# A change to a kernel

A Trainium2 kernel in raw Bass. Each change is traced through the code before it is run; then its result is given, and at the end why.

## The inputs

From the reference program:

~~~python
kernel_name = 'mk_gps_d2_gnn_r16_2b2e33'
~~~

The reference program's inputs, by name, type and shape:

~~~text
x: float32 [3125, 256]
src: int32 [100000]
dst: int32 [100000]
edge_attr_64: float32 [100000, 64]
L0_gnn_Wq: float32 [256, 256]
L0_gnn_Wk: float32 [256, 256]
L0_gnn_Wv: float32 [256, 256]
L0_gnn_W1: float32 [64, 256]
L0_gnn_b1: float32 [256]
L0_gnn_W2: float32 [256, 8]
L0_gnn_b2: float32 [8]
L0_gnn_Wo: float32 [256, 256]
L0_gnn_bo: float32 [256]
L0_mix_w_qkv: float32 [256, 768]
L0_mix_b_qkv: float32 [768]
L0_mix_kln_g: float32 [32]
L0_mix_kln_b: float32 [32]
L0_mix_vln_g: float32 [32]
L0_mix_vln_b: float32 [32]
L0_mix_w1: float32 [256, 256]
L0_mix_b1: float32 [256]
L0_mix_w2: float32 [256, 256]
L0_mix_b2: float32 [256]
L0_ffn_gate_w: float32 [256, 8]
L0_ffn_gate_b: float32 [8]
L0_ffn_w1: float32 [8, 256, 1024]
L0_ffn_b1: float32 [8, 1024]
L0_ffn_w2: float32 [8, 1024, 256]
L0_ffn_b2: float32 [8, 256]
L1_gnn_W1: float32 [256, 256]
L1_gnn_W2: float32 [256, 256]
L1_gnn_b: float32 [256]
L1_mix_Wqkv: float32 [768, 256]
L1_mix_ln1_g: float32 [256]
L1_mix_ln1_b: float32 [256]
L1_mix_W1: float32 [256, 256]
L1_mix_b1: float32 [256]
L1_mix_W2: float32 [256, 256]
L1_mix_b2: float32 [256]
L1_mix_ln2_g: float32 [256]
L1_mix_ln2_b: float32 [256]
L1_ffn_attention_mask: float32 [8, 1, 1, 256]
L1_ffn_wr: float32 [256, 1]
L1_ffn_br: float32 [1]
L1_ffn_w1: float32 [256, 1024]
L1_ffn_b1: float32 [1024]
L1_ffn_w2: float32 [1024, 256]
L1_ffn_b2: float32 [256]
~~~

## The kernel

This version passes the check below. Parts that the changes do not touch are left out, as marked.

~~~python
from contextlib import ExitStack
import concourse.bass as bass
from concourse import mybir
F32 = mybir.dt.float32
BF16 = mybir.dt.bfloat16
I32 = mybir.dt.int32
U16 = mybir.dt.uint16
ALU = mybir.AluOpType
ACT = mybir.ActivationFunctionType
AX_X = mybir.AxisListType.X
N, E, D, H, FE = 3125, 100000, 256, 8, 64
HD = D // H
P = 128
RT = 125
NT = N // RT
EW = 128
# ... lines 17 to 19 left out
GT = 16
EG = ET // GT
WIDE = ((0, 112), (112, RT))
QT = 4
NQ = GT // QT
EP = 112
EK = ET // EP
KC = D // P
RW = D + H
PP, PK = 98, 8
# ... lines 30 to 41 left out
GR = GI * IR
GL = 9
# ... lines 44 to 48 left out
EXPERTS, FF = 8, 1024
CAP = -(-5 * N // (4 * EXPERTS))
CAPR = 500
FC = FF // P
TOPK = N // 2 - 1
UT = 4
# ... lines 55 to 64 left out
    def ps(name, cols=512):
        return ctx.enter_context(nc.psum_tensor(f"{s}_{name}", [P, cols], F32))
# ... lines 67 to 84 left out
def prepare(nc, K, I):
    ctx, sb, ps, sem = stage(nc, "prep")
    with ctx:
        W = PK * EW
# ... lines 89 to 92 left out
        first = sb("first", [PP, W])
# ... lines 94 to 157 left out
        def _(sp):
            sp.dma_start(dst_i[:], I["dst"].rearrange(e3, p=PP)).then_inc(dst_in, 16)
            for a, b in ((1, PP - 1), (PP - 1, PP)):
                sp.dma_start(prev_i[a:b, :], I["dst"][a * W - 1:b * W - 1].rearrange(e3, p=b - a)).then_inc(dst_in, 16)
            sp.dma_start(prev_i[0:1, 1:W], I["dst"][0:W - 1].rearrange(e3, p=1)).then_inc(dst_in, 16)
# ... lines 163 to 192 left out
        def _(pool):
            pool.memset(zero[:], 0.0).then_inc(zeroed, 1)
            pool.memset(zerof[:], 0.0).then_inc(zeroed, 1)
            pool.memset(K.ident[:], 0.0).then_inc(made, 1)
# ... lines 197 to 374 left out
class Norm:
    def __init__(self, K, sb, ps, sem):
        self.K = K
# ... lines 378 to 404 left out
    def act_deviations(self, act):
        act.wait_ge(self.eps_set, 1)
        act.wait_ge(self.step, 2 * NT)
        act.activation(self.dev[:], self.mv[:, :, 1], ACT.Sqrt, bias=self.eps[:]).then_inc(self.dev_ready, 1)
# ... lines 409 to 414 left out
    def act_tile(self, act, i, u, again, used):
# ... lines 416 to 418 left out
        act.activation(self.xt[u][:], self.psT[u % 2][:, 0:KC * RT].rearrange("p (c n) -> p c n", c=KC),
                       ACT.Copy).then_inc(self.xt_ready, 1)
# ... lines 421 to 447 left out
def node_tables(nc, K, I):
    ctx, sb, ps, sem = stage(nc, "tab")
    with ctx:
# ... lines 451 to 544 left out
        def _(pool):
# ... lines 546 to 554 left out
            bias = bm[:].rearrange("p t n -> p (t n)")
# ... lines 556 to 585 left out
            def place(g, i, u, again):
                pool.wait_ge(q_cut, i + 1)
                pool.wait_ge(q_placed, i + 1)
                pool.nop(nofuse=True)
# ... lines 590 to 637 left out
        def _(act):
            act.wait_ge(consts, 3)
            norm.act_deviations(act)
            def turn(g, i, u, again):
                norm.act_tile(act, i, u, again, m_done)
                act.activation(K.xt[:, :, bass.ds(i * RT, RT)],
                               norm.psT[u % 2][:, 0:KC * RT].rearrange("p (c n) -> p c n", c=KC), ACT.Copy).then_inc(xt_kept, 1)
            def queries(g, i, u, again):
# ... lines 646 to 648 left out
                act.activation(qcut[u][:, 0:D], psQ[0:RT, 0:D], ACT.Copy, scale=float(HD) ** -0.5).then_inc(q_high, 1)
            def middle(g, i, u, again):
                act.wait_ge(q_rest, i + 1)
                act.activation(qcut[u][:, D:2 * D], qres[RING[u]][:], ACT.Copy).then_inc(q_mid, 1)
            def keep(g, i, u, again):
# ... lines 654 to 656 left out
                act.activation(kvrow[RING[u]][:], psKV[0:RT, :], ACT.Copy).then_inc(kv_taken, 1)
# ... lines 658 to 662 left out
            def deviations(g, i, u, again):
# ... lines 664 to 666 left out
                act.activation(hdev[:], hvar[:], ACT.Sqrt, bias=eps[0:RT, :], scale=1.0 / HD).then_inc(hdev_ready, 1)
            staggered(act, (turn, 0), (queries, 1), (keep, 1), (deviations, 2), (squares, 1), (middle, 2))
        @block.tensor
        def _(pe):
            pe.wait_ge(w_in, W_IN)
            pe.wait_ge(consts, 4 + P // HD)
            pe.matmul(psS[:, 0:D], zero[:, 0:P], zero[:], start=True, stop=False, skip_group_check=True)
# ... lines 674 to 699 left out
            def accumulate(g, i, u, again):
                pe.wait_ge(kvn_ready, 2 * i + 2)
                for c in range(KC):
                    m = pe.matmul(psS[:, c * P:(c + 1) * P], kvn[RING[u]][:, c * P:(c + 1) * P],
                                  kvn[RING[u]][:, D + c * P:D + (c + 1) * P], start=False, stop=isinstance(i, int) and i == NT - 1,
                                  skip_group_check=True)
                m.then_inc(summed, 1)
            staggered(pe, (turn, 0), (products, 1), (accumulate, 4))
def wait(eng, sem, n):
    if not isinstance(n, int) or n > 0:
        eng.wait_ge(sem, n)
def there(x, n):
    return not isinstance(x, int) or x < n
def group_turns(eng, turn):
    last = (EG - 1) // 2
    turn(0)
    with eng.Fori(1, last - 1) as it:
        turn(it)
    turn(last - 1)
# ... lines 719 to 724 stand in the diff
        SW = 7 * H
        NW = 2
        w1 = sb("w1", [P, D])
        b1 = sb("b1", [P, KC])
        w2s = sb("w2s", [P, KC, SW])
        w2f = sb("w2f", [P, P])
        b2 = sb("b2", [P, 1])
        idx = [sb(f"idx{p}", [EW, GT], I32) for p in range(2)]
        kv = [sb(f"kv{p}", [EW, GT, 2 * D]) for p in range(2)]
        qw = sb("qw", [P, NW, QT, 3 * D], BF16)
        sgb = [sb(f"sgb{h}", [P, GT // 2 * EW], BF16) for h in range(2)]
        ef = [sb(f"ef{h}", [P, 4, EW]) for h in range(2)]
        neg = [sb(f"neg{p}", [P, EW + 1]) for p in range(2)]
        hid = sb("hid", [P, KC, 4, 2, EW])
        sc = sb("sc", [EW, GT * H])
        st = sb("st", [P, EW])
        fmx = sb("fmx", [P, EW])
        gmx = sb("gmx", [P, EW])
        ex = sb("ex", [P, EW])
        exg = sb("exg", [EW, GT * H])
        prod = sb("prod", [EW, QT, D])
        vals = [sb(f"vals{b}", [EW, QT, RW]) for b in range(2)]
        onehot = [sb(f"onehot{b}", [EW, QT, P]) for b in range(2)]
# ... lines 748 to 758 stand in the diff
        mb1 = sb("mb1", [P, KC])
        mw2 = sb("mw2", [P, KC, D])
        obias = sb("obias", [RT, 2, D])
        both = sb("both", [RT, D])
        mq = sb("mq", [P, KC, RT])
        mr = sb("mr", [P, KC, RT])
        warm = sb("warm", [P, 1])
        mh = mq
        w1_in = sem("w1_in")
# ... lines 768 to 772 left out
        rows_in = [[sem(f"rows_in{p}{q}", kept=K.kept) for q in range(NQ)] for p in range(2)]
# ... lines 774 to 778 left out
        hid_ready = sem("hid_ready")
        slots_ready = sem("slots_ready")
        q_done = sem("q_done")
        prod_ready = sem("prod_ready")
        sc_ready = sem("sc_ready")
        st_done = sem("st_done")
        st_ready = sem("st_ready")
# ... lines 786 to 792 left out
        hot_ready = sem("hot_ready")
        vals_ready = sem("vals_ready")
        exv_ready = sem("exv_ready")
        out_done = sem("out_done")
        row_ready = sem("row_ready")
# ... lines 798 to 808 left out
        AHEAD = NQ + 1
        NX = EG * NQ
        @block.sync
        def _(sp):
# ... lines 813 to 825 left out
            def load_segments(G, h):
                w = GT // 2 * EW
                sp.dma_start(sgb[h][:], K.seg_d[bass.ds((2 * G + h) * w, w)].unsqueeze(0).to_broadcast([P, w])
                             ).then_inc(sgb_in[h], 16)
            def load_neg(G, p):
                sp.dma_start(neg[p][:], K.neg_d[bass.ds(G * GT, GT), :].unsqueeze(1).to_broadcast([GT, H, EW + 1])
                             ).then_inc(neg_in[p], 16)
            def store(Q, b):
                at = ranks(Q, 1, 2)
                part = K.part_d[bass.ds(Q * QT * P, QT * P), :].rearrange("(t s) f -> s t f", s=P)
                sp.dma_start(part[0:QS], rows[b][0:QS].bitcast(I32)).then_inc(rows_out[b], 16)
                sp.dma_start(part[QS:P], rows[b][QS:P].bitcast(I32), cond=at[0] < NARROW).then_inc(rows_out[b], 16)
            for half in range(2):
                sp.dma_start(w1[half * FE:(half + 1) * FE, :], I["L0_gnn_W1"]).then_inc(w1_in, 16)
# ... lines 840 to 844 left out
            for c in range(KC):
                sp.dma_start(w2s[:, c, 3 * H:4 * H], I["L0_gnn_W2"][c * P:(c + 1) * P, :]).then_inc(w2_in, 16)
            sp.dma_start(w2f[:, 0:H], I["L0_gnn_W2"][0:P, :]).then_inc(w2_in, 16)
            sp.dma_start(b2[:], I["L0_gnn_b2"].rearrange("(h o) -> h o", o=1).unsqueeze(0).to_broadcast([GT, H, 1])
# ... lines 849 to 867 left out
            for X in range(NW, NW + AHEAD):
# ... lines 869 to 882 left out
            def turn(it):
                for p in group_parts(it):
                    G = 2 * it + p
                    if there(G + 2, EG):
                        wait(sp, gmx_ready, G + 1)
                        load_neg(G + 2, p)
                    for q in range(NQ):
                        Q = G * NQ + q
                        X = Q + AHEAD + NW
                        if there(X, NX):
                            sp.wait_ge(q_done, 2 * (Q + AHEAD + 1))
                            load_windows(X, (q + 1) % NW)
                        sp.wait_ge(row_ready, QT * (Q + 1))
# ... lines 896 to 906 left out
        def _(pool):
            pool.memset(w2s[:], 0.0).then_inc(w2_zeroed, 1)
            pool.memset(w2f[:], 0.0).then_inc(w2_zeroed, 1)
            pool.memset(qw[:], 0.0).then_inc(qw_zeroed, 1)
            def add_biases(it):
                if isinstance(it, int) and it == 0:
                    pool.wait_ge(obias_in, 32)
                    pool.tensor_tensor(both[:], obias[:, 0, :], obias[:, 1, :], ALU.add).then_inc(both_ready, 1)
                    pool.wait_ge(both_ready, 1)
                xi = K.x[:, bass.ds(it, 1), :].rearrange("p o d -> p (o d)")
                pool.tensor_tensor(xi, xi, both[:], ALU.add).then_inc(biased, 1)
            def turn(it):
                for p in group_parts(it):
                    G = 2 * it + p
                    if p == 1 or not there(G + 1, EG):
                        add_biases(it)
                    pool.wait_ge(idx_ready, G + 1)
                    for q in range(NQ):
                        wait(pool, vals_ready, (G - 2) * NQ + q + 1)
                        pool.nop(nofuse=True)
                        for t in range(q * QT, (q + 1) * QT):
                            pool.indirect_dma_start(kv[p][:, t, :], None, K.kv_d,
                                                    bass.IndirectOffsetOnAxis(ap=idx[p][:, t:t + 1], axis=0)
                                                    ).then_inc(rows_in[p][q], 16)
            group_turns(pool, turn)
        @block.vector
        def _(dve):
            def indices(G, p):
                dve.tensor_copy(idx[p][:], K.src_t[:, bass.ds(G * GT, GT)]).then_inc(idx_ready, 1)
            def slot_marks(X, s, g):
                h = s // 2
                wait(dve, q_done, 2 * (X - 1))
                dve.wait_ge(sgb_in[h], 16 * (g + 1))
                dve.tensor_tensor(slots[s % 2][:], sgb[h][:, (s % 2) * QT * EW:(s % 2 + 1) * QT * EW],
                                  K.rowb[:].to_broadcast([P, QT * EW]), ALU.is_equal).then_inc(slots_ready, 1)
            def products(X, pp, s, g, h):
# ... lines 943 to 945 left out
                wait(dve, sc_ready, X)
                dve.tensor_tensor(prod[:, 2 * h:2 * h + 2, :], ps_q[h][:].rearrange("e (t d) -> e t d", t=2),
                                  kv[pp][:, s * QT + 2 * h:s * QT + 2 * h + 2, 0:D], ALU.mult).then_inc(prod_ready, 1)
            def sums(X, s, G):
                dve.wait_ge(prod_ready, 2 * X + 2)
                if s == 0:
                    wait(dve, st_done, G)
                dve.tensor_reduce(sc[:, s * QT * H:(s + 1) * QT * H],
                                  prod[:].rearrange("e t (h d) -> e (t h) d", d=HD), AX_X, ALU.add).then_inc(sc_ready, 1)
            def forward_max(G, p, it):
                dve.wait_ge(st_ready, G + 1)
                dve.wait_ge(neg_in[p], 16 * (it + 1))
                wait(dve, max_kept, 2 * G)
                dve.tensor_tensor_scan(fmx[:], neg[p][:, 0:EW], st[:], -BIG, ALU.add, ALU.max).then_inc(fmx_ready, 1)
# ... lines 960 to 963 left out
            def less_max(G):
                dve.wait_ge(gmx_ready, G + 1)
                dve.tensor_tensor(st[:], st[:], gmx[:], ALU.subtract).then_inc(dif_ready, 1)
                dve.tensor_copy(K.mfirst[:, bass.ds(G, 1)], gmx[:, 0:1]).then_inc(max_kept, 1)
                dve.tensor_copy(K.mlast[:, bass.ds(G, 1)], fmx[:, EW - 1:EW]).then_inc(max_kept, 1)
            def mix_values(it):
                dve.wait_ge(mix_mm, 4 * it + 2)
                dve.tensor_tensor(mr[:], ps_m[:, 0:KC * RT].rearrange("p (c n) -> p c n", c=KC),
                                  K.xt[:, :, bass.ds(it * RT, RT)], ALU.add).then_inc(mix_dve, 1)
            def mix_add(it):
# ... lines 974 to 976 left out
                dve.tensor_tensor(xi, xi, ps_m[0:RT, 0:D].rearrange("p (o d) -> p o d", o=1), ALU.add).then_inc(mix_dve, 1)
# ... lines 978 to 981 left out
            for X in range(NQ):
# ... lines 983 to 985 left out
                if X == NQ - 1:
                    indices(2, 0)
                slot_marks(X + 2, (X + 2) % NQ, (X + 2) // NQ)
            forward_max(0, 0, 0)
            products(NQ, 1, 0, 0, 0)
            backward_max(0, 0)
            products(NQ, 1, 0, 0, 1)
            less_max(0)
            sums(NQ, 0, 1)
            def turn(it):
                for p in group_parts(it):
                    G = 2 * it + p
                    more = there(G + 1, EG)
                    for q in range(NQ):
                        Q = G * NQ + q
                        X = Q + AHEAD
                        s = (q + 1) % NQ
                        pp = p if q == NQ - 1 else 1 - p
                        gx = it + 1 if (q == NQ - 1 or p) else it
                        wait(dve, out_done, QT * (Q - 1))
                        dve.tensor_tensor(onehot[q % 2][:], K.col[:].unsqueeze(1).to_broadcast([EW, QT, P]),
                                          K.seg_t[:, bass.ds(Q * QT, QT)].unsqueeze(2).to_broadcast([EW, QT, P]),
                                          ALU.is_equal).then_inc(hot_ready, 1)
                        if q == 0:
                            dve.wait_ge(exg_ready, G + 1)
                        dve.tensor_tensor(vals[q % 2][:, :, 0:D].rearrange("e t (h d) -> e t h d", h=H),
                                          kv[p][:, q * QT:(q + 1) * QT, D:2 * D].rearrange("e t (h d) -> e t h d", h=H),
                                          exg[:, q * QT * H:(q + 1) * QT * H].rearrange("e (t h) -> e t h", t=QT)
                                          .unsqueeze(3).to_broadcast([EW, QT, H, HD]), ALU.mult).then_inc(vals_ready, 1)
                        if there(X + 1, NX):
                            slot_marks(X + 1, (q + 2) % NQ, G + 1 if q < NQ - 2 else G + 2)
                        scan = q == NQ - 1 and more
# ... lines 1018 to 1026 left out
                        if there(X, NX):
                            products(X, pp, s, gx, 0)
                            products(X, pp, s, gx, 1)
                            sums(X, s, G + 2 if q == NQ - 1 else G + 1)
# ... lines 1031 to 1034 left out
        @block.scalar
        def _(act):
            act.wait_ge(w1_in, W1_IN)
            def hidden(G, half, k):
                n = 4 * half + k
                c, par = k // 2, k % 2
                act.wait_ge(hid_done, 8 * G + n + 1)
                act.activation(hid[:, c, :, par, :], ps_h[n % 2][:].rearrange("p (b e) -> p b e", b=4),
                               ACT.Relu, bias=b1[:, c:c + 1]).then_inc(hid_ready, 1)
# ... lines 1044 to 1050 stand in the diff
                act.activation(ex[:], st[:], ACT.Exp).then_inc(ex_ready, 1)
            def turned_exponents(G):
                act.wait_ge(ex_turned, G + 1)
                wait(act, vals_ready, NQ * G)
                wait(act, exv_ready, NQ * G)
                act.activation(exg[:], ps_m[:, EC:EC + P], ACT.Copy).then_inc(exg_ready, 1)
            def denominators(Q, q, G):
                if q == 0:
                    act.wait_ge(exg_ready, G + 1)
                wait(act, out_done, QT * (Q - 1))
                act.activation(vals[q % 2][:, :, D:RW],
                               exg[:, q * QT * H:(q + 1) * QT * H].rearrange("e (t h) -> e t h", t=QT),
                               ACT.Copy).then_inc(exv_ready, 1)
            def mix_first(it):
                act.wait_ge(mix_in, MIX_IN)
                act.wait_ge(mix_mm, 4 * it + 1)
                for c in range(KC):
                    act.activation(mq[:, c, :], ps_m[:, c * RT:(c + 1) * RT], ACT.Identity, bias=mbq[:, c:c + 1]
                                   ).then_inc(mix_act, 1)
            def mix_second(it):
                act.wait_ge(mix_mm, 4 * it + 3)
                for c in range(KC):
                    act.activation(mh[:, c, :], ps_m[:, c * RT:(c + 1) * RT], ACT.Gelu, bias=mb1[:, c:c + 1]
                                   ).then_inc(mix_act, 1)
                act.activation(warm[:], mb1[:, 0:1], ACT.Exp)
            for half in range(2):
                for k in range(4):
                    hidden(0, half, k)
            act.wait_ge(w2_in, W2_IN)
            scores(0)
# ... lines 1081 to 1083 left out
            def turn(it):
                for p in group_parts(it):
                    G = 2 * it + p
                    more = there(G + 1, EG)
                    for q in range(NQ):
                        Q = G * NQ + q
                        if q < NQ - 1:
                            denominators(Q + 1, q + 1, G)
                        if q == NQ - 1 and more:
                            scores(G + 1)
                        if q == NQ - 1 and not more:
                            mix_second(it)
                        for t in range(QT):
                            if t % 2 == 0 and q < 2 and more:
                                hidden(G + 1, q, t)
                                hidden(G + 1, q, t + 1)
                            if t == 0 and q == 0:
                                if p == 0:
                                    mix_first(it)
                                else:
                                    mix_second(it)
# ... lines 1105 to 1111 stand in the diff
                        denominators((G + 1) * NQ, 0, G + 1)
            group_turns(act, turn)
        @block.tensor
        def _(pe):
            pe.wait_ge(w1_in, W1_IN)
            def hidden(G, half, k):
                n = 4 * half + k
                c, par = k // 2, k % 2
                if k == 0:
                    pe.wait_ge(ef_in[half], 16 * (G + 1))
                wait(pe, hid_ready, 8 * G + n - 1)
                pe.matmul(ps_h[n % 2][:], w1[par * FE:(par + 1) * FE, c * P:(c + 1) * P],
                          ef[half][par * FE:(par + 1) * FE, :, :].rearrange("p b e -> p (b e)"),
                          start=True, stop=True).then_inc(hid_done, 1)
            def scores(G, half):
# ... lines 1127 to 1144 stand in the diff
                for h in range(2):
                    wait(pe, prod_ready, 2 * X + h - 1)
                    for t in (2 * h, 2 * h + 1):
                        for k in range(3):
                            m = pe.matmul(ps_q[h][:, (t % 2) * D:(t % 2 + 1) * D], slots[s % 2][:, t * EW:(t + 1) * EW],
                                          qw[:, s % NW, t, k * D:(k + 1) * D], start=k == 0, stop=k == 2)
                    m.then_inc(q_done, 1)
            def turn_exponents(G):
                pe.wait_ge(ex_ready, G + 1)
                wait(pe, mix_dve, G)
                pe.transpose(ps_m[:, EC:EC + P], ex[:], K.ident[:]).then_inc(ex_turned, 1)
            def mix_query(it):
                pe.wait_ge(mix_in, MIX_IN)
                pe.wait_ge(exg_ready, 2 * it + 1)
                wait(pe, mix_dve, 2 * it)
                for co in range(KC):
                    for c in range(KC):
                        m = pe.matmul(ps_m[:, co * RT:(co + 1) * RT], mwq[:, c, co * P:(co + 1) * P],
                                      K.xt[:, c, bass.ds(it * RT, RT)], start=c == 0, stop=c == KC - 1)
                m.then_inc(mix_mm, 1)
            def mix_attend(it):
                pe.wait_ge(mix_act, 4 * it + 2)
                for c in range(KC):
                    m = pe.matmul(ps_m[:, c * RT:(c + 1) * RT], K.mkv[:, c, :], mq[:, c, :], start=True, stop=True)
                m.then_inc(mix_mm, 1)
            def mix_hidden(it, G):
                pe.wait_ge(exg_ready, G + 1)
                pe.wait_ge(mix_dve, 2 * it + 1)
                for co in range(KC):
                    for c in range(KC):
                        m = pe.matmul(ps_m[:, co * RT:(co + 1) * RT], mw1[:, c, co * P:(co + 1) * P],
                                      mr[:, c, :], start=c == 0, stop=c == KC - 1)
                m.then_inc(mix_mm, 1)
            def mix_out(it):
                pe.wait_ge(mix_act, 4 * it + 4)
                for c in range(KC):
                    m = pe.matmul(ps_m[0:RT, 0:D], mh[:, c, :], mw2[:, c, :], start=c == 0, stop=c == KC - 1)
                m.then_inc(mix_mm, 1)
            for half in range(2):
                for k in range(4):
                    hidden(0, half, k)
                pe.wait_ge(w2_in, W2_IN)
                scores(0, half)
            for X in range(NQ):
                queries(X, X, 0)
            query_scores(0)
            queries(NQ, 0, 1)
            turn_exponents(0)
            def turn(it):
                for p in group_parts(it):
                    G = 2 * it + p
                    more = there(G + 1, EG)
                    for q in range(NQ):
                        Q = G * NQ + q
                        X = Q + AHEAD
                        if more and q == 1:
                            scores(G + 1, 0)
                        if more and q == 2:
                            scores(G + 1, 1)
                        if more and q == 3:
                            query_scores(G + 1)
                        if q == 3 and not more:
                            mix_hidden(it, G)
                        if more and q < 2:
                            hidden(G + 1, q, 0)
                            hidden(G + 1, q, 1)
                        if there(X, NX):
                            queries(X, (q + 1) % NQ, G + 1 if q < NQ - 1 else G + 2)
                        if q == 0:
                            if p == 0:
                                mix_query(it)
                            else:
                                mix_hidden(it, G)
                        pe.wait_ge(hot_ready, Q + 1)
                        pe.wait_ge(vals_ready, Q + 1)
                        pe.wait_ge(exv_ready, Q + 1)
                        for t in range(QT):
                            if t == 2 and more and q < 2:
# ... lines 1223 to 1230 stand in the diff
                                mix_attend(it)
                            else:
                                mix_out(it)
                    if more:
                        turn_exponents(G + 1)
                    else:
                        mix_out(it)
            group_turns(pe, turn)
def same_owner(dve, K, drow, mask, made):
    for k in range(EK):
        dve.tensor_scalar(mask[:, k].rearrange("e c m -> e (c m)"), drow[:], K.dfirst[:, k:k + 1], None, ALU.is_equal).then_inc(made, 1)
def join_attention(nc, K, I):
    ctx, sb, ps, sem = stage(nc, "join")
    with ctx:
        first = sb("first", [H, ET])
# ... lines 1246 to 1258 left out
        edge0 = sb("edge0", [EP, EK, RW])
        JW = RW + H
# ... lines 1261 to 1269 left out
        base = sb("base", [EP, EK, RW])
        row = sb("row", [RT, NT, RW])
# ... lines 1272 to 1307 left out
        def _(sp):
# ... lines 1309 to 1315 left out
            for dst, src in ((first, K.mfirst_d), (last, K.mlast_d)):
                sp.dma_start(dst[:].rearrange("h (t g) -> h t g", t=GT), src.rearrange("(t h) g -> h t g", h=H)).then_inc(t_in, 16)
# ... lines 1318 to 1321 left out
        def _(pool):
            pool.memset(base[:], 0.0).then_inc(cleared, 1)
            pool.wait_ge(owned, 8)
            pool.nop(nofuse=True)
# ... lines 1326 to 1330 left out
            pool.nop(nofuse=True)
# ... lines 1332 to 1335 left out
            for k in range(EK):
                pool.wait_ge(base_ready, k + 1)
                pool.nop(nofuse=True)
# ... lines 1339 to 1342 left out
            pool.nop(nofuse=True)
# ... lines 1344 to 1347 left out
        def _(dve):
# ... lines 1349 to 1372 left out
            then(dve.tensor_copy(fmx[:].rearrange("h (g t) -> h t g", t=GT), first[:].rearrange("h (t g) -> h t g", t=GT)))
            then(dve.tensor_copy(bmx[:].rearrange("h (g t) -> h t g", t=GT), last[:].rearrange("h (t g) -> h t g", t=GT)))
            then(dve.tensor_copy(first[:], fmx[:]))
# ... lines 1376 to 1381 left out
            then(dve.tensor_tensor_scan(bmx[:, ::-1], bopen[:, ::-1], first[:, ::-1], -BIG, ALU.add, ALU.max))
# ... lines 1383 to 1400 left out
            for k in range(EK):
# ... lines 1402 to 1404 left out
                if k == 0:
                    dve.tensor_tensor(rhs[:, :, D:RW], edge0[:, :, D:RW], K.join[:, :, 0:H], ALU.mult).then_inc(rhs_ready, 1)
                    dve.tensor_copy(rhs[:, :, RW:JW], K.join[:, :, H:2 * H]).then_inc(rhs_ready, 1)
            dve.wait_ge(base_in, 16 * EK)
            for k in range(EK):
                dve.wait_ge(joined, k + 1)
                J = psS[k % 3][0:EP, :]
                dve.tensor_tensor(base[:, k, 0:D].rearrange("p (h d) -> p h d", h=H),
                                  base[:, k, 0:D].rearrange("p (h d) -> p h d", h=H),
                                  J[:, RW:JW].unsqueeze(2).to_broadcast([EP, H, HD]), ALU.mult).then_inc(scaled, 1)
                dve.tensor_tensor(base[:, k, D:RW], base[:, k, D:RW], J[:, RW:JW], ALU.mult).then_inc(scaled, 1)
                dve.wait_ge(scaled, 2 * k + 2)
                dve.tensor_tensor(base[:, k, :], base[:, k, :], J[:, 0:RW], ALU.add).then_inc(base_ready, 1)
            def mean(i):
# ... lines 1419 to 1421 left out
                dve.tensor_scalar(den[b][:], row[:, i, D:RW], 1e-30, None, ALU.max).then_inc(den_ready, 1)
# ... lines 1423 to 1440 left out
        def _(act):
# ... lines 1442 to 1444 left out
            for i in range(NT):
# ... lines 1446 to 1448 left out
                act.activation(outt[i % 2][:], psT[i % 2][:, 0:KC * RT].rearrange("p (c n) -> p c n", c=KC),
                               ACT.Copy).then_inc(outt_ready, 1)
# ... lines 1451 to 1486 left out
def route_experts(nc, K, I):
    ctx, sb, ps, sem = stage(nc, "route")
    with ctx:
# ... lines 1490 to 1547 left out
        W = EXPERTS * UN
# ... lines 1549 to 1650 left out
        def _(act):
            act.wait_ge(eps_set, 1)
            def deviations(g):
                own = slice(g * UN, (g + 1) * UN)
                act.wait_ge(moments, (g + 1) * UN)
                act.activation(dev[:, own], mv[:, own, 1], ACT.Sqrt, bias=eps[:]).then_inc(dev_ready, 1)
            deviations(0)
            deviations(1)
            for g in range(NG):
                for i in range(g * UN, (g + 1) * UN):
# ... lines 1661 to 1665 left out
                    act.activation(xt[i % UN][:], psT[i % 2][:, 0:KC * RT].rearrange("p (c n) -> p c n", c=KC),
                                   ACT.Copy).then_inc(xt_ready, 1)
# ... lines 1668 to 1670 left out
        def _(pe):
# ... lines 1672 to 1686 left out
            def count(g):
                pe.wait_ge(chosen, g + 1)
                fl = hote[:].rearrange(flat)
                pe.matmul(psB[0:RT, 0:W], K.ones[0:RT, 0:RT], fl, start=True, stop=True).then_inc(counted, 1)
                pe.matmul(psA[0:RT, 0:W], K.tri[0:RT, 0:RT], fl, start=True, stop=True).then_inc(counted, 1)
# ... lines 1692 to 1699 left out
class Items:
    def __init__(self, K, I, sb, sem):
        self.K, self.I = K, I
        W = PK * EW
# ... lines 1704 to 1726 left out
        K, e3 = self.K, "(p k) -> p k"
# ... lines 1728 to 1732 left out
        K = self.K
# ... lines 1734 to 1771 left out
        K = self.K
# ... lines 1773 to 1775 left out
        pool.nop(nofuse=True)
# ... lines 1777 to 1797 left out
class Degrees:
    CH, CT, HW = 7, 14, 32
    def __init__(self, K, sb, ps, sem):
        self.K = K
# ... lines 1802 to 1807 left out
        self.ps = ps("deg_ps")
# ... lines 1809 to 1830 left out
    def dve_keep(self, dve):
        ident, n = self.K.ident, 0
        dve.tensor_copy(self.pick[:], ident[:, 0:NT]).then_inc(self.parted, 1)
        for q in range(1, 4):
            n += 1
            dve.wait_ge(self.parted, n)
            dve.tensor_tensor(self.pick[:], self.pick[:], ident[:, self.HW * q:self.HW * q + NT], ALU.add).then_inc(self.parted, 1)
# ... lines 1838 to 1841 left out
    def pe_fold(self, pe):
        pe.wait_ge(self.parted, 5)
        pe.matmul(self.ps[0:RT, RT:RT + NT], self.part[:], self.pick[:], start=True, stop=True,
                  skip_group_check=True).then_inc(self.folded, 1)
class Final:
    def __init__(self, K, tiles, rt, out, sb, sem):
        self.K, self.tiles, self.rt, self.out = K, tiles, rt, out
# ... lines 1849 to 1855 left out
        self.row_ready = sem("end_row_ready")
# ... lines 1857 to 1863 left out
    def pool_rows(self, pool):
# ... lines 1865 to 1870 left out
        for Y in range(self.tiles):
            pool.wait_ge(self.row_ready, Y + 1)
# ... lines 1873 to 1876 left out
    def dve_row(self, dve, Y, y, bias, y_ready):
        dve.tensor_tensor(self.row[:, Y, :], y, bias[:, 0:D], ALU.add).then_inc(y_ready, 1)
        first = self.tiles - 2 * UT
# ... lines 1880 to 1885 left out
        for Z in range(3 * n, 3 * n + 3) if n < UT else (Y,):
            dve.wait_ge(y_ready, Z + 1)
            dve.scalar_tensor_tensor(out=self.row[:, Z, :], in0=self.row[:, Z, :], scalar=self.own[:, Z, D:D + 1],
                                     in1=self.own[:, Z, 0:D], op0=ALU.mult, op1=ALU.add).then_inc(self.row_ready, 1)
def networks(nc, K, I, s, units, rt, weights, bias1, bias2, func, src, dst, count=False, final=False):
    ctx, sb, ps, sem = stage(nc, s)
    MT = UT
    UR = MT * rt
    shared = not callable(weights)
    nb = 1 if shared else units
    with ctx:
# ... lines 1897 to 1901 left out
        b2 = sb("b2", [rt, nb * D])
        rows = [sb(f"rows{b}", [rt, MT, D]) for b in range(2)]
        rowt = [sb(f"rowt{b}", [P, KC, UR]) for b in range(2)]
        hid = sb("hid", [P, FC, UR])
# ... lines 1906 to 1919 left out
        hid_ready = sem("hid_ready")
# ... lines 1921 to 1937 left out
        def _(sp):
            def load_rows(e, p):
                sp.dma_start(rows[p][:], src[bass.ds(e * UR, UR), :].rearrange("(t p) d -> p t d", p=rt)).then_inc(rows_in[p], 16)
# ... lines 1941 to 1945 left out
            sp.dma_start(b2[:], bias2.to_broadcast([rt, nb * D])).then_inc(b_in, 16)
# ... lines 1947 to 1979 left out
        def _(pe):
            pe.wait_ge(b_in, 32)
            pe.transpose(psT[0][:, 0:nb * FC], b1r[:], K.ident[0:nb * FC, 0:nb * FC]).then_inc(b1_turned, 1)
# ... lines 1983 to 1991 left out
            def turn(it, again, more):
                if not again:
                    turn_rows(0, 0, 0, True)
                for p in range(2):
# ... lines 1996 to 1998 left out
                    for f in range(FC):
                        if again or p or f >= 2:
                            pe.wait_ge(hid_ready, FC * e + f - 1)
# ... lines 2002 to 2009 left out
                    pe.wait_ge(hid_ready, FC * (e + 1))
# ... lines 2011 to 2023 left out
        def _(act):
            def turn(it, again, more):
                for p in range(2):
                    e = it * 2 + p
                    act.wait_ge(bu_ready, e + 1)
                    for f in range(FC):
                        act.wait_ge(hid_done, FC * e + f + 1)
                        act.activation(hid[:, f, :], psH[f % 2][:, 0:UR], func, bias=b1u[:, f:f + 1]).then_inc(hid_ready, 1)
            pairs(act, turn)
        @block.vector
        def _(dve):
# ... lines 2035 to 2043 left out
            def turn(it, again, more):
                if not again:
                    keep_turned(0, 0, False)
                for p in range(2):
                    e = it * 2 + p
                    if again or p:
                        dve.wait_ge(hid_ready, FC * e)
# ... lines 2051 to 2080 left out
def message_tables(nc, K, I):
    ctx, sb, ps, sem = stage(nc, "mtab")
    with ctx:
# ... lines 2084 to 2250 left out
        def _(act):
            act.activation(root[:], K.deg[:], ACT.Sqrt).then_inc(root_ready, 1)
            def scale(i):
                act.wait_ge(row_in[i % UN], 16 * (i // UN + 1))
                act.activation(row[i % UN][:], row[i % UN][:], ACT.Copy, scale=K.prob[:, i:i + 1]).then_inc(scaled, 1)
            def deviation(g):
# ... lines 2257 to 2260 left out
                act.activation(dev[:, own], mv[:, own, 1], ACT.Sqrt, bias=eps[:]).then_inc(dev_ready, 1)
            def first(i):
# ... lines 2263 to 2267 left out
                act.activation(frow[i % UN][:], K.xrow[:, i, :], ACT.Copy, scale=K.rdeg[:, i:i + 1]).then_inc(frow_ready, 1)
                act.activation(K.fp[:, i, 0, :], K.xrow[:, i, :], ACT.Copy, scale=K.rdeg[:, i:i + 1]).then_inc(first_ready, 1)
            def keep_turned(i):
                act.wait_ge(turned, i + 1)
                act.activation(K.xt[:, :, i * RT:(i + 1) * RT],
                               psT[i % 2][:, 0:KC * RT].rearrange("p (c n) -> p c n", c=KC), ACT.Copy).then_inc(xt_kept, 1)
            def second(i):
                act.wait_ge(less_first, i + 1)
                act.activation(K.fp[:, i, 1, :], frow[i % UN][:], ACT.Copy).then_inc(second_ready, 1)
            def values(i):
# ... lines 2278 to 2280 left out
                act.activation(vv[i % UN][:], psV[i % 2][0:RT, 0:D], ACT.Copy).then_inc(vv_ready, 1)
# ... lines 2282 to 2295 left out
        def _(pe):
# ... lines 2297 to 2317 left out
            def accumulate(i):
                pe.wait_ge(kk_ready, i + 1)
                pe.wait_ge(vv_ready, i + 1)
                for c in range(KC):
                    kc = kk[i % UN][:, c * P:(c + 1) * P]
                    pe.matmul(psS[:, c * P:(c + 1) * P], kc, vv[i % UN][:, c * P:(c + 1) * P], start=False, stop=False,
                              skip_group_check=True)
# ... lines 2325 to 2331 left out
def edge_messages(nc, K, I):
    ctx, sb, ps, sem = stage(nc, "msg")
    with ctx:
# ... lines 2335 to 2339 left out
        rows = [sb(f"rows{a}", [GR, D]) for a in range(3)]
        gb = sb("gb", [RT, 4, D])
        b1 = sb("b1", [P, KC])
        b2 = sb("b2", [RT, D])
# ... lines 2344 to 2356 left out
        st = [sb(f"st{b}", [RT, 6]) for b in range(2)]
# ... lines 2358 to 2361 left out
        ps_o = [ps(f"ps_o{b}") for b in range(3)]
        ps_m = ps("ps_m")
# ... lines 2364 to 2372 left out
        row_ready = sem("row_ready")
# ... lines 2374 to 2390 left out
        AHEAD = 2
# ... lines 2392 to 2416 left out
        def _(sp):
# ... lines 2418 to 2420 left out
            sp.dma_start(b2[:], bcast_row(I["L1_mix_b2"], RT)).then_inc(w_in, 16)
            def turn(it):
                for gl in range(GL):
                    g = it * GL + gl
                    sp.wait_ge(row_ready, g + 1)
                    sp.dma_start(K.part1_d[bass.ds(g * GR, GR), :], rows[gl % 3][:].bitcast(I32)).then_inc(rows_out[gl % 3], 16)
# ... lines 2427 to 2430 left out
        def _(pe):
# ... lines 2432 to 2455 left out
            def mix(it, what, j, later):
                T = it * UN + j - later
                if what == "query":
                    wait(pe, step_a, MA * (T - 1) + 5)
# ... lines 2460 to 2464 left out
                if what == "attend":
                    pe.wait_ge(step_a, MA * T + 2)
# ... lines 2467 to 2471 left out
                if what == "turn":
                    pe.wait_ge(step_a, MA * (T + 1))
                    wait(pe, step_b, MD * (T - 1) + 1)
# ... lines 2475 to 2478 left out
                if what == "hidden":
                    pe.wait_ge(x1t_ready, T + 1)
# ... lines 2481 to 2485 left out
                if what == "out":
                    pe.wait_ge(mh_ready, KC * (T + 1))
# ... lines 2488 to 2490 left out
            def turn(it):
                for gl in range(GL):
                    g = it * GL + gl
                    more = there(g + 1, UN * GL)
                    pe.wait_ge(at_ready, NB * (g + 1))
                    wait(pe, row_ready, g - 2)
# ... lines 2497 to 2514 left out
        def _(pool):
            pool.wait_ge(w_in, W_IN)
            def add_bias(it, what, j, later):
                T = it * UN + j - later
                if what == "hidden":
                    pool.wait_ge(x1_turned, T + 1)
                    pool.tensor_tensor(x1[held(j - later)][:], x1[held(j - later)][:], b2[:], ALU.add).then_inc(residual, 1)
# ... lines 2522 to 2532 left out
        def _(act):
            for r in range(1, TB, 2):
                act.wait_ge(code_turned, r + 1)
                for k, out in enumerate((code_t, lo_t)):
                    act.activation(turned_to(out, r), turned_from(k, r), ACT.Copy).then_inc(codes_act, 1)
            act.wait_ge(w_in, W_IN)
            def keep(g, gl, b):
                i0, n = BANKS[b]
                act.wait_ge(counted, NB * g + b + 1)
                if b == 0:
                    wait(act, rows_done, g - 2)
                act.activation(at[gl % 3][:, :, IR * i0:IR * (i0 + n)].rearrange("p h (i r) -> p h i r", r=IR),
                               ps_a[(NB * gl + b) % 3][0:RT, 0:n * IC].rearrange("p (i h r) -> p h i r", i=n, r=IR),
                               ACT.Copy).then_inc(at_ready, 1)
            def mix(it, what, j, later):
                T = it * UN + j - later
                if what == "query":
                    act.wait_ge(step_a, MA * T + 1)
                    act.activation(qexp[:], qlow[:], ACT.Exp).then_inc(qexp_ready, 1)
                if what == "attend":
                    act.wait_ge(step_a, MA * T + 8)
                    act.activation(dev[0][:], mv[0][:, 1:2], ACT.Sqrt, bias=eps[:, 0:1]).then_inc(dev1_ready, 1)
                if what == "turn":
                    act.wait_ge(x1_turned, T + 1)
                    act.activation(x1t[:], ps_n[:, 0:KC * RT].rearrange("p (c n) -> p c n", c=KC), ACT.Copy).then_inc(x1t_ready, 1)
                if what == "hidden":
                    act.wait_ge(hidden_done, T + 1)
                    for c in range(KC):
                        act.activation(mh[:, c, :], ps_n[:, c * RT:(c + 1) * RT], ACT.Gelu, bias=b1[:, c:c + 1]).then_inc(mh_ready, 1)
                if what == "out":
                    act.wait_ge(step_b, MD * T + 3)
                    act.activation(dev[1][:], mv[1][:, 1:2], ACT.Sqrt, bias=eps[:, 1:2]).then_inc(dev2_ready, 1)
            def turn(it):
                for gl in range(GL):
                    g = it * GL + gl
                    more = there(g + 1, UN * GL)
# ... lines 2569 to 2584 left out
        def _(dve):
# ... lines 2586 to 2602 left out
            def mix(it, what, j, later):
                T = it * UN + j - later
# ... lines 2605 to 2669 left out
    ctx, sb, ps, sem = stage(nc, "mjoin")
# ... lines 2671 to 2857 left out
def route_topk(nc, K, I):
    ctx, sb, ps, sem = stage(nc, "topk")
    with ctx:
# ... lines 2861 to 2872 left out
        half = sb("half", [RT, NT, 2])
# ... lines 2874 to 2892 left out
        more = sb("more", [RT, 1])
# ... lines 2894 to 3059 left out
        K = Kept(ctx)
        K.x = sb("x", [RT, NT, D])
        K.ident = sb("ident", [P, P])
        K.tri = sb("tri", [P, P])
        K.ones = sb("ones", [P, P])
        K.col = sb("col", [P, P])
        K.colb = sb("colb", [P, P], BF16)
        K.row_i = sb("row_i", [P, 1], I32)
        K.rowf = sb("rowf", [P, 1])
        K.rowb = sb("rowb", [P, 1], BF16)
        K.identb = sb("identb", [P, P], BF16)
        K.deg = sb("deg", [RT, NT])
        K.mfirst = sb("mfirst", [P, EG])
        K.mlast = sb("mlast", [P, EG])
        K.part_d = dram("part", [ET * P, RW], I32)
        K.has = sb("has", [RT, NT])
        K.rdeg = sb("rdeg", [RT, NT])
        K.join = sb("join", [EP, EK, 2 * H + 1])
        K.tilebase = sb("tilebase", [P, NT])
        K.prob = sb("prob", [RT, NT])
        K.slot = sb("slot", [RT, NT], I32)
        K.ebuf_d = dram("ebuf", [EXPERTS * CAPR, D])
        K.ey_d = dram("ey", [EXPERTS * CAPR, D])
        K.part1_d = dram("part1", [UN * GL * GR, D], I32)
        K.pick_d = dram("pick", [ET, PW], BF16)
        K.v_d = dram("v", [ET])
        K.ends_d = dram("ends", [ET])
        K.row0_d = dram("row0", [ET])
        K.startp = sb("startp", [RT, NT, 2], I32)
        K.far = sb("far", [1, 2], I32)
        K.bidx = sb("bidx", [EP, EK, 2], I32)
        K.start_d = dram("start", [N + 1, 2], I32)
        K.tbuf_d = dram("tbuf", [UT * TU * TKR, D])
        K.sel_d = dram("sel", [UT * TU * TKR, D + 2])
        K.mks = sb("mks", [P, KC, H])
        K.weight = sb("weight", [RT, NT])
        K.mfirst_d = dram("mfirst", [P, EG])
        K.mlast_d = dram("mlast", [P, EG])
        K.src_hi, K.src_lo = (sb(n, [EW, ET], BF16) for n in ("shi", "slo"))
        K.dfirst = sb("dfirst", [EP, EK])
        K.xt = sb("xt", [P, KC, N])
        K.mkv = sb("mkv", [P, KC, P])
        K.kv_d = dram("kv", [N + 1, 2 * D])
        K.qc_d = dram("qc", [QR, 3 * D], BF16)
        K.tile_d = dram("tile", [ET, TW])
        K.seg_d = dram("seg", [ET * EW], BF16)
        K.neg_d = dram("neg", [ET, EW + 1])
        K.cont_d = dram("cont", [ET])
        K.dfirst_d = dram("dfirst", [ET])
        K.code_d = dram("code", [ET])
        K.single_d = dram("single", [ET])
# ... lines 3111 to 3121 left out
        K.pk = sb("pk", [P, IB, PW], BF16)
        K.row0 = sb("row0", [EP, EK])
        K.e0 = sb("e0", [EP, EK], I32)
        layer0_experts(nc, K, I)
        K.wqkv_t = sb("wqkv_t", [P, KC, 3 * D])
        K.w1_t = sb("w1_t", [P, KC, D])
        K.w2_t = sb("w2_t", [P, KC, D])
        K.xrow = sb("xrow", [RT, NT, D])
        K.fp = sb("fp", [RT, NT, 3, D], BF16)
# ... lines 3131 to 3133 left out
        K.xw = K.fp[:].rearrange("p i t d -> p i (t d)").bitcast(F32)[:, :, 0:D + 2]
# ... lines 3135 to 3168 left out
~~~

## The check

Each version is built for the chip and then run in the instruction-level simulator with its race detector on. The run must end, and the outputs must be finite and agree with the reference within bounds. A version can fail by a data race, a semaphore race, a deadlock, NaN or inf, wrong values, a read of memory that it has not written, or a refusal by the build. The simulator fills memory that was never written with NaN and refuses most reads of bytes that still belong to an earlier tile.

## Change 1, to the kernel above

~~~diff
--- before.py
+++ after.py
@@ -719,6 +719,10 @@
     turn(last)
 def group_parts(it):
     return range(1 if isinstance(it, int) and 2 * it + 1 >= EG else 2)
+def out_bank(n):
+    return 1 if n == GT - 1 else n % 3
+def out_since(n):
+    return {0: 4, 1: 2, 2: 4, GT - 1: 2}.get(n, 3)
 def edge_attention(nc, K, I):
     ctx, sb, ps, sem = stage(nc, "edge")
     with ctx:
@@ -748,11 +752,11 @@
         slots = [sb(f"slots{b}", [P, QT * EW], BF16) for b in range(2)]
         rows = [sb(f"rows{b}", [P, QT, RW]) for b in range(2)]
         ps_q = [ps(f"ps_q{b}") for b in range(2)]
-        ps_o = [ps(f"ps_o{b}") for b in range(2)]
+        ps_o = [ps(f"ps_o{b}") for b in range(3)]
         ps_h = [ps(f"ps_h{b}") for b in range(2)]
-        ps_s = ps("ps_s")
         ps_m = ps("ps_m")
         EC = 2 * P
+        SC = 3 * P
         mwq = sb("mwq", [P, KC, D])
         mbq = sb("mbq", [P, KC])
         mw1 = sb("mw1", [P, KC, D])
@@ -1044,7 +1048,7 @@
             def scores(G):
                 act.wait_ge(st_done, G + 1)
                 wait(act, ex_ready, G)
-                act.activation(st[:], ps_s[:, 0:EW], ACT.Identity, bias=b2[:]).then_inc(st_ready, 1)
+                act.activation(st[:], ps_m[:, SC:SC + EW], ACT.Identity, bias=b2[:]).then_inc(st_ready, 1)
             def exponents(G):
                 act.wait_ge(dif_ready, G + 1)
                 wait(act, ex_turned, G)
@@ -1105,7 +1109,7 @@
                             if t == 0:
                                 wait(act, rows_out[q % 2], 32 * (2 * G + q // 2))
                             act.wait_ge(out_done, Q * QT + t + 1)
-                            act.activation(rows[q % 2][:, t, :], ps_o[t % 2][:, 0:RW], ACT.Copy).then_inc(row_ready, 1)
+                            act.activation(rows[q % 2][:, t, :], ps_o[out_bank(q * QT + t)][:, 0:RW], ACT.Copy).then_inc(row_ready, 1)
                     if more:
                         exponents(G + 1)
                         turned_exponents(G + 1)
@@ -1127,18 +1131,18 @@
                 pe.wait_ge(hid_ready, 8 * G + 4 * half + 4)
                 if half == 0:
                     wait(pe, st_ready, G)
-                    pe.matmul(ps_s[:, 0:EW], w2f[:], hid[:, 0, 0, 0, :], start=True, stop=False, skip_group_check=True)
+                    pe.matmul(ps_m[:, SC:SC + EW], w2f[:], hid[:, 0, 0, 0, :], start=True, stop=False, skip_group_check=True)
                 for c in range(KC):
                     for par in range(2):
                         i = 2 * half + par
                         for b in range(4):
                             if half == 0 and c == 0 and par == 0 and b == 0:
                                 continue
-                            pe.matmul(ps_s[32 * b:32 * (b + 1), 0:EW], w2s[:, c, (3 - i) * H:(3 - i) * H + 32],
+                            pe.matmul(ps_m[32 * b:32 * (b + 1), SC:SC + EW], w2s[:, c, (3 - i) * H:(3 - i) * H + 32],
                                       hid[:, c, b, par, :], start=False, stop=False, skip_group_check=True)
             def query_scores(G):
                 pe.wait_ge(sc_ready, NQ * (G + 1))
-                pe.matmul(ps_s[:, 0:EW], sc[:], K.ident[:], start=False, stop=True, skip_group_check=True).then_inc(st_done, 1)
+                pe.matmul(ps_m[:, SC:SC + EW], sc[:], K.ident[:], start=False, stop=True, skip_group_check=True).then_inc(st_done, 1)
             def queries(X, s, g):
                 pe.wait_ge(qw_in[s % NW], (QT + 1) * 16 * (2 * g + s // NW + 1))
                 pe.wait_ge(slots_ready, X + 1)
@@ -1223,8 +1227,8 @@
                                 hidden(G + 1, q, 2)
                                 hidden(G + 1, q, 3)
                             T = Q * QT + t
-                            wait(pe, row_ready, T - 1)
-                            pe.matmul(ps_o[t % 2][:, 0:RW], onehot[q % 2][:, t, :], vals[q % 2][:, t, :],
+                            wait(pe, row_ready, T - out_since(q * QT + t) + 1)
+                            pe.matmul(ps_o[out_bank(q * QT + t)][:, 0:RW], onehot[q % 2][:, t, :], vals[q % 2][:, t, :],
                                       start=True, stop=True).then_inc(out_done, 1)
                         if q == 1:
                             if p == 0:
~~~

### Trace

1. The hunks in order.
   - Helpers: `out_bank(n)` gives a bank index 0..2, and `out_since(n)` gives a reuse distance.
   - Allocation: `ps_o` goes from 2 to 3 banks, `ps_s` disappears, and `SC = 3 * P` = 384 is added.
   - ACT `scores`: reads `ps_m[:, 384:512]` instead of `ps_s`.
   - ACT output copy: reads `ps_o[out_bank(q * QT + t)]`.
   - PE `scores` and `query_scores`: write `ps_m[:, 384:512]`, flags unchanged.
   - PE output matmul: new bank, and the wait becomes `row_ready >= T - out_since(n) + 1`.

2. Space and shape. Banks before: 2+2+2+1+1 = 8. Banks after: `ps_q` 2, `ps_o` 3, `ps_h` 2, `ps_m` 1, again 8. `SC + EW` = 512 fp32 = 2048 bytes, exactly the end of the bank. The mix uses columns 0:250 (KC * RT) or 0:256, and the transpose uses 256:384. Column ranges are disjoint. PE writes fp32 PSUM and ACT reads it, both legal.

3. Does the three-bank rotation of `ps_o` ever overwrite an unread bank? For n = 0..15 the banks are 0,1,2,0,1,2,0,1,2,0,1,2,0,1,2,1.
   - n=3 reuses n=0, distance 3.
   - n=14 reuses n=11, distance 3.
   - n=15 reuses bank 1 of n=13, distance 2, table 2.
   - Next group: n=0 reuses n=12, distance 4; n=1 reuses n=15, distance 2; n=2 reuses n=14, distance 4. All match the table.

   Row T-d is read once `row_ready` is T-d+1, which is the new wait. In `turn(0)`, T=0 gives -3 and T=1 gives 0, both skipped on unused banks. T=2 gives -1, skipped; T=3 gives 1, so row 0 has been copied. Inside `Fori`, T=32, n=0 waits for 29, so row 28 (n=12) has been copied. The last group ends at n=15 with distance 2. The ACT copy waits for `out_done >= Q * QT + t + 1` and uses the same `out_bank`, so both sides agree.

4. Did something else lean on the older, tighter wait `T - 1`? `vals` and `onehot` are rewritten only after `out_done >= QT * (Q - 1)`, by DVE and by ACT separately. `rows` is guarded by `rows_out`. Neither needs PE to be held by `row_ready`. This closes.

5. The prologue for the moved scores. PE runs `scores(0, 0)`, `scores(0, 1)`, then `query_scores(0)`, with only `ps_h` and `ps_q` writes between. `turn_exponents(0)` waits for `ex_ready >= 1`, which follows `st_ready` through DVE and ACT. Group 0 therefore accumulates intact, and ACT has read it before the transpose clears anything.

6. Can `scores(G + 1, 0)` meet a read of `ps_m`? Take G=0, q=1. `mix_query(0)` ran at q=0, and ACT `mix_first(0)` reads columns 0:250. PE waits for `hid_ready >= 12`. On ACT the order at q=0 is hidden(1,0,0), hidden(1,0,1), `mix_first`, then at t=2 hidden(1,0,2) and hidden(1,0,3). The twelfth increment is the completion of hidden(1,0,3), behind `mix_first` in ACT's strict FIFO. For p=1 the same place holds `mix_second`. Earlier DVE reads are covered by `mix_dve >= 2*it` in `mix_query` and `2*it + 1` in `mix_hidden`. `turned_exponents` is covered by the `exg_ready` waits of those two. This access closes.

7. Is `scores(G + 1, 1)` equally covered? Trace G=0, it=0. At the end of q=1, `mix_attend(0)` writes `ps_m[:, 0:250]` and raises `mix_mm` to 2. DVE `mix_values(0)` waits for `mix_mm >= 2` and reads `ps_m[:, 0:250]`. Next on PE, at q=2, comes `scores(1, 1)`, whose wait is `hid_ready >= 8 + 4 + 4` = 16. The sixteenth increment is ACT's hidden(1,1,3), whose matmul PE issued at t=2 of q=1, before `mix_attend`. ACT's path to it needs `hid_done`, `out_done` and `exg_ready`; none follows `mix_values(0)`. The wait can be met before `mix_attend` finishes.

8. So nothing orders DVE's read of `ps_m` columns 0:250 with PE's writes to columns 384:512. The position of the `mix_values` call in the DVE turn is in omitted lines; taken to stand before the products of q=2, whose `q_done` waits would cover the writes, its read follows `mix_attend`, and PE has no `mix_dve` wait before the writes. The Trainium skill's PSUM page says that a TensorE write and a VectorE read on one bank and quadrant collide even with disjoint columns, and that guards go by bank × quadrant. Every partition quadrant is written by the four `b` blocks and read by DVE's 128-partition operand. In the untouched code, `turn_exponents` has `wait(pe, mix_dve, G)` although its columns 256:384 are disjoint from the mix's. The moved scores got no such wait.

9. A middle pair repeats it. At it=5, p=0 (G=10), PE raises `mix_mm` to 22 and goes on to `scores(11, 1)` on `hid_ready >= 96`. At p=1 (G=11), `mix_out(5)` raises it to 24; `mix_add(5)` reads `ps_m[0:RT, 0:D]` while `scores(12, 1)` waits only for `hid_ready >= 104`. The last group has no `more`, hence no scores after its mixes.

10. Does the accumulation itself survive? `scores(1, 0)` opens with `start=True` and leaves the group open. `mix_attend(0)` then issues `start=True` twice into all 128 partitions of the same bank. The Trainium skill's PSUM page says that this clears the written bits of the whole bank over the quadrants written, keeping data. `scores(1, 1)` uses `start=False`, so its first write per quadrant overwrites columns 384:512. For i=2 the stationary slice is `w2s[:, c, H:H + 32]`, whose nonzero columns land at rows 16..23 of each quadrant; the others become zero. The half 0 sums for i=0 and i=1 are lost. `query_scores(1)` then adds the query part only onto those rows. For odd groups `mix_out` does the same to partitions 0..124, whose write touches all four quadrants. This is deterministic, finite and wrong for half the edge tiles from group 1 on.

11. `query_scores(G + 1)` at q=3 waits for `sc_ready >= NQ * (G + 2)`, reached by the DVE sums of q=2. Whether that also follows the mix reads depends on the omitted DVE lines. ACT's read in `scores(G + 1)` waits for `st_done`. PE's next `ps_m` write is `turn_exponents`, behind `ex_ready`, so that read is safe.

12. Weighing. The `ps_o` rotation is sound. Merging `ps_s` into `ps_m` brings two faults in the first turn: an unordered same-bank access between PE `scores(1, 1)` and DVE `mix_values(0)`, and lost partial sums. The lost sums are certain, but show only when outputs are compared. The missing order is independent of timing and is met during the run by a detector that counts PSUM bank conflicts. The forecast is a data race on the `ps_m` bank, with wrong values as the alternative if disjoint columns are not counted as a conflict.

Verdict before the run: it fails with a data race (chance of passing: 2 in 100).

### Result

The version failed with a data race.

~~~text
PsumBankConflict: PSUM bank conflict (core 0): DVE READ(edge_ps_m) and the earlier PE WRITE(edge_ps_m) both use PSUM bank 7, partitions 0-31, and nothing orders them: the earlier instruction is PE instruction #460 and engine DVE is only synchronized with PE instructions through #451.
Prior Instruction I-6915 :  PE Matmult out=[dt.float32@edge_ps_m_set+384:[[512, 32], [1, 128]]] in=[dt.float32@edge_hid_set+1024:[[2048, 128], [1, 128]], dt.float32@edge_w2s_set+64:[[112, 128], [1, 32]]] start_tensor_calc=False stop_tensor_calc=False tile_size=(128, 32) tile_position=(0, 0) 
Current Instruction I-5343 : DVE TensorTensor wait:S[edge_mix_mm]>=2 out=[dt.float32@edge_mr_set:[[250, 128], [1, 250]]] in=[dt.float32@edge_ps_m_set:[[512, 128], [1, 250]], dt.float32@all_xt_set:[[6250, 128], [3125, 2], [1, 125]]] op=AluOpType.add  update:S[edge_mix_dve]++1
~~~

## Trying a fix

Steps 7, 8 and 10 found this: PE #460 is a scores(1, 1) matmul, and the DVE read is mix_values(0), which knows PE only through #451. The repair must finish each mix read before scores opens its group, and keep mix matmuls outside that group.

~~~diff
--- before.py
+++ after.py
@@ -1132,4 +1132,5 @@
                 if half == 0:
                     wait(pe, st_ready, G)
+                    wait(pe, mix_dve, G)
                     pe.matmul(ps_m[:, SC:SC + EW], w2f[:], hid[:, 0, 0, 0, :], start=True, stop=False, skip_group_check=True)
                 for c in range(KC):
@@ -1202,4 +1203,11 @@
                         Q = G * NQ + q
                         X = Q + AHEAD
+                        if there(X, NX):
+                            queries(X, (q + 1) % NQ, G + 1 if q < NQ - 1 else G + 2)
+                        if q == 1:
+                            if p == 0:
+                                mix_attend(it)
+                            else:
+                                mix_out(it)
                         if more and q == 1:
                             scores(G + 1, 0)
@@ -1213,6 +1221,4 @@
                             hidden(G + 1, q, 0)
                             hidden(G + 1, q, 1)
-                        if there(X, NX):
-                            queries(X, (q + 1) % NQ, G + 1 if q < NQ - 1 else G + 2)
                         if q == 0:
                             if p == 0:
@@ -1231,9 +1237,4 @@
                             pe.matmul(ps_o[out_bank(q * QT + t)][:, 0:RW], onehot[q % 2][:, t, :], vals[q % 2][:, t, :],
                                       start=True, stop=True).then_inc(out_done, 1)
-                        if q == 1:
-                            if p == 0:
-                                mix_attend(it)
-                            else:
-                                mix_out(it)
                     if more:
                         turn_exponents(G + 1)
~~~

Waiting for mix_dve >= G covers the mix reads of both parities, and moving mix_attend and mix_out ahead of scores(G + 1, 0) leaves no start=True inside the score group. Queries go first, so DVE products at q=1 can run while PE waits. The main risk is a deadlock if an omitted DVE line places mix_add after the products of q=2; the message shows mix_values stands earlier, and mix_add likely shares its place. Chance of passing: 80 in 100.

The patched version passed the check.

The run confirms that the patched version ends, without a reported race and with outputs in bounds; it was not run on a chip. The patch cures both faults and keeps the three `ps_o` banks. It gives up running the scores beside the mix's DVE reads, and the mix's place behind the outputs of q=1. The place of `mix_add` was a guess at omitted lines, and the move of `queries` was not tested alone.

## Why change 1 failed

The rule is in the Trainium skill's PSUM page: order is needed per bank × quadrant, even for disjoint columns. A chip can be harmed, since that page measures collisions and wrong reads for a TensorE write against a VectorE read. A second rule there: a `start=True` clears the written bits of its whole bank over the quadrants it writes. Before the change the separate bank `ps_s` kept the scores clear of both.

The trace in hindsight. Steps 7 and 8 decided the reported race, and step 10 found the second fault. In step 10, "adds the query part only onto those rows" is false if "those rows" means rows 16..23, the rows it names. `query_scores` writes all 128 partitions, so the query part reaches every row; hidden sums survive at rows 16..31 of each quadrant, because i=3 adds rows 24..31. Half the tiles losing their i=0 and i=1 sums still stands. Step 7's list of ACT's waits leaves out `mix_in` and `mix_mm >= 1` in `mix_first(0)`; neither follows `mix_values(0)`, so its conclusion holds.

Step 8 left the place of `mix_values` in omitted lines; the verdict needs it ahead of the products of q=2, whose `q_done` waits would cover `scores(1, 1)`, and the message shows it there. The result settles that disjoint columns of one bank count as a conflict. The failing run stopped there, so it showed neither the lost sums nor the later pairs of step 9. In the patched version `wait(pe, mix_dve, G)` covers `mix_values` for odd score groups and `mix_add` for even ones, and the mix's matmuls stand outside each open group. The `ps_o` rotation of step 3 recounts correctly, and the patched version passed with it.

To carry over. When an accumulation moves into a PSUM bank that other work shares, check each other engine's access to that bank for an order against every matmul of the open group that touches the same quadrant, disjoint columns included, and check whether another `start=True` on the same bank and quadrant falls inside the group.
